# A change to a kernel

A Trainium2 kernel in raw Bass. Each change is traced through the code before it is run; then its result is given, and at the end why.

## The inputs

From the reference program:

~~~python
kernel_name = 'mk_flamingo_gated_d2_seqx_r8_7550d1'
~~~

The reference program's inputs, by name, type and shape:

~~~text
x: float32 [32, 100, 256]
ctx_512: float32 [32, 1444, 64]
g_xattn: float32 [2]
g_ffn: float32 [2]
L0_xattn_Wq: float32 [256, 256]
L0_xattn_Wkv_expand: float32 [512, 64]
L0_xattn_Wout: float32 [256, 256]
L0_ffn_router_w: float32 [8, 256]
L0_ffn_w_gate: float32 [8, 176, 256]
L0_ffn_w_up: float32 [8, 176, 256]
L0_ffn_w_down: float32 [8, 256, 176]
L1_xattn_Wq: float32 [2048, 256]
L1_xattn_w_kc_q: float32 [16, 128, 192]
L1_xattn_w_kc_kv: float32 [16, 128, 64]
L1_xattn_W_qr: float32 [16, 192, 64]
L1_xattn_W_kr: float32 [16, 64, 64]
L1_xattn_Wo: float32 [256, 2048]
L1_ffn_w1: float32 [1024, 256]
L1_ffn_b1: float32 [1024]
L1_ffn_gamma: float32 [1024]
L1_ffn_beta: float32 [1024]
L1_ffn_w2: float32 [256, 1024]
L1_ffn_b2: float32 [256]
~~~

## The kernel

This version passes the check below. Parts that the changes do not touch are left out, as marked.

~~~python
from contextlib import ExitStack
import concourse.bass as bass
from concourse import mybir
F32 = mybir.dt.float32
F32R = mybir.dt.float32r
BF16 = mybir.dt.bfloat16
U32 = mybir.dt.uint32
ALU = mybir.AluOpType
ACT = mybir.ActivationFunctionType
AX = mybir.AxisListType
B, S, D = 32, 100, 256
LK, DL = 1444, 64
# ... lines 13 to 17 left out
H = 16
HD = D // H
E, I = 8, 176
RAW = E * I * KT
IT = E * I // 128
HK, CQ, R = 128, 192, 64
# ... lines 24 to 29 left out
F = 1024
EPS = 1e-5
PRIMED = 1
ROUND = 12582912.0
def keys_of(r):
    return KP if r < 4 else KP - 1
def layernorm_stats(v, x, stats, mv, ve, n, done, at, carrier):
    for j in range(n):
        v.bn_stats(stats[:, j, :], x(j)).then_inc(done, 1)
    v.wait_ge(done, PRIMED + at + n)
    v.sem_inc(carrier, 1)
    for j in range(n):
        v.bn_aggr(mv[:, j, :], stats[:, j, :]).then_inc(done, 1)
    v.wait_ge(done, PRIMED + at + 2 * n)
    v.tensor_scalar(ve[:, 0:n], mv[:, 0:n, 1], EPS, None, ALU.add).then_inc(done, 1)
def phase_load(nc, ctx, sem, io, m):
    loaded, gates = sem("inputs_loaded"), sem("gates_ready")
    with nc.Block() as block:
        @block.sync
        def _(sp):
            sp.dma_start(m.ident[:], io["ident"]).then_inc(loaded, 16)
            sp.dma_start(m.gates[:, 0:2], io["g_xattn"].partition_broadcast(128)).then_inc(loaded, 16)
            sp.dma_start(m.gates[:, 2:4], io["g_ffn"].partition_broadcast(128)).then_inc(loaded, 16)
            sp.wait_ge(loaded, 16 * 3)
        @block.scalar
        def _(a):
            a.wait_ge(loaded, 16 * 3)
            a.activation(m.tg[:], m.gates[:], ACT.Tanh).then_inc(gates, 1)
        @block.vector
        def _(v):
            v.memset(m.mhalf[:], -0.5).then_inc(gates, 1)
            v.wait_ge(loaded, 16 * 3)
            v.tensor_copy(m.identr[:], m.ident[:]).then_inc(gates, 1)
def phase_l0_attention(nc, outer, sem, io, m):
    NQ = 4
    counters = []
    with ExitStack() as ctx:
        sb = lambda n, s, d=F32: ctx.enter_context(nc.sbuf_tensor(n, s, d))
        ps = lambda n, s, d=F32: ctx.enter_context(nc.psum_tensor(n, s, d))
        def count(name):
            counters.append(sem(name))
            return counters[-1]
        wq_raw, wo, wk_raw, wv_raw = m.cvo[:, 0:KT, :], m.cvo[:, KT:2 * KT, :], m.cvo[0:DL, 2 * KT, :], m.cvo[0:DL, 2 * KT + 1, :]
        wq = [sb(f"a_wq{i}", [128, KT, D], F32R) for i in range(2)]
        wk = [sb(f"a_wk{i}", [DL, D], F32R) for i in range(2)]
        wv = [sb(f"a_wv{i}", [DL, D], F32R) for i in range(2)]
        lat = sb("a_lat", [S, B * DL])
        mask_raw = sb("a_mask_raw", [S, S])
        mask = sb("a_mask", [S, 4, S], BF16)
        identb = sb("a_identb", [128, 128], BF16)
        parity = sb("a_parity", [128, 2])
        latg = sb("a_latg", [S, G + 1, DL])
        stats, mv, ve, rstd = sb("a_stats", [S, G, 6]), sb("a_mv", [S, G, 2]), sb("a_ve", [S, G]), sb("a_rstd", [S, G])
        xn = sb("a_xn", [S, G, D])
        xt = [sb(f"a_xt{i}", [128, KT, T], F32R) for i in range(2)]
        latt = [sb(f"a_latt{i}", [DL, T], F32R) for i in range(2)]
        qt = sb("a_qt", [128, KT, T])
        kbd = sb("a_kbd", [128, KT, 2, T])
        va = sb("a_va", [S, G, H, HD + 1])
        mx = sb("a_mx", [S, NQ, 4])
        diff = sb("a_diff", [S, NQ, 4, S])
        prob = sb("a_prob", [S, NQ, 4, S])
        pt = sb("a_pt", [S, 2, 4, S])
        rden = sb("a_rden", [S, H])
        cn = sb("a_cn", [S, D])
        ct = sb("a_ct", [128, KT, S])
        s_ps = ps("a_s_ps", [128, 4, 512])
        p_ps = ps("a_p_ps", [128, 2, 512])
        o_ps = ps("a_o_ps", [128, 512])
        f_ps = ps("a_f_ps", [128, 512])
        w_loaded, w_ready = sem("a_w_loaded"), count("a_w_ready")
        x_first, x_rest, moe_split = sem("a_x_first"), sem("a_x_rest"), count("a_moe_split")
        ln, rstd_ready, xn_ready = count("a_ln"), count("a_rstd_ready"), count("a_xn_ready")
        dense_mm, vec_out, act_out = count("a_dense_mm"), count("a_vec_out"), count("a_act_out")
        split_hi, latg_ready = count("a_split_hi"), count("a_latg_ready")
        mask_done, s_ready, max_ready, diff_ready = count("a_mask_done"), count("a_s_ready"), count("a_max_ready"), count("a_diff_ready")
        prob_ready, pt_ready, pt_copied, pv_done = count("a_prob_ready"), count("a_pt_ready"), count("a_pt_copied"), count("a_pv_done")
        rden_ready, cn_ready, ct_ready, ct_copied = count("a_rden_ready"), count("a_cn_ready"), count("a_ct_ready"), count("a_ct_copied")
        f_ready, x_added = count("a_f_ready"), count("a_x_added")
        NLOAD = 7
        NW = 10
        LATENTS, ROWS0, ROWS1, KEYS0, VALUES0, VALUES1, KEYS1, QUERIES0, QUERIES1 = range(9)
        ND = 9
        VEC_OUT = (LATENTS, ROWS0, ROWS1, KEYS1, QUERIES0, QUERIES1)
        ACT_OUT = (KEYS0, VALUES0, VALUES1)
        def heads(q):
            return [8 * k + 2 * q + e for k in range(KT) for e in range(2)]
        with nc.Block() as block:
            @block.sync
            def _(sp):
                for c in counters:
                    sp.sem_inc(c, PRIMED)
                sp.dma_start(wq_raw, io["L0_WqT"].rearrange("(k p) n -> p k n", p=128)).then_inc(w_loaded, 16)
                sp.dma_start(wk_raw, io["L0_WkvT"][:, 0:D]).then_inc(w_loaded, 16)
                sp.dma_start(wv_raw, io["L0_WkvT"][:, D:2 * D]).then_inc(w_loaded, 16)
                sp.dma_start(wo, io["L0_WoutT"].rearrange("(k p) n -> p k n", p=128)).then_inc(w_loaded, 16)
                sp.dma_start(lat[:].rearrange("s (b d) -> s b d", b=B),
                             io["ctx_512"][:, 0:S, :].rearrange("b s d -> s b d")).then_inc(w_loaded, 16)
                sp.dma_start(mask_raw[:], io["causal"]).then_inc(w_loaded, 16)
                sp.dma_start(parity[:], io["parity"]).then_inc(w_loaded, 16)
                for c in range(4):
                    sp.dma_start(m.x[:, c * 8 * D:(c + 1) * 8 * D].rearrange("s (b d) -> s b d", b=8),
                                 io["x"][c * 8:(c + 1) * 8].rearrange("b s d -> s b d")).then_inc(x_rest if c else x_first, 16)
                for i, n in enumerate(("L0_gateT", "L0_upT", "L0_downT")):
                    w = io[n].rearrange("(k p) n -> p k n", p=128)
                    sp.dma_start(m.moe_raw[i].rearrange("p (k n) -> p k n", k=w.shape[1]), w).then_inc(m.moe_loaded, 16)
                sp.wait_ge(w_loaded, 16 * NLOAD)
                sp.wait_ge(x_first, 16)
                sp.wait_ge(x_rest, 16 * 3)
                sp.wait_ge(m.moe_loaded, 16 * 3)
            @block.gpsimd
            def _(g):
                g.wait_ge(w_loaded, 16 * NLOAD)
                with g.Fori(0, NG) as it:
                    g.wait_ge(dense_mm, PRIMED + it * ND)
                    g.tensor_copy(latg[:, 0:G, :].rearrange("s j d -> s (j d)"), lat[:, bass.ds(it * G * DL, G * DL)]).then_inc(latg_ready, 1)
                    g.wait_ge(ln, PRIMED + (it + 1) * (2 * G + 1))
                    g.tensor_tensor(rstd[:], ve[:], m.mhalf[0:S, 0:G], ALU.pow).then_inc(rstd_ready, 1)
            @block.vector
            def _(v):
                v.wait_ge(w_loaded, 16 * NLOAD)
                for raw, w in ((wq_raw, wq), (wk_raw, wk), (wv_raw, wv)):
                    v.tensor_copy(w[0][:], raw).then_inc(w_ready, 1)
                v.wait_ge(w_ready, PRIMED + 3)
                for raw, w in ((wq_raw, wq), (wk_raw, wk), (wv_raw, wv)):
                    v.tensor_tensor(w[1][:], raw, w[0][:].bitcast(F32), ALU.subtract).then_inc(w_ready, 1)
                v.tensor_copy(mask[:], mask_raw[:].unsqueeze(1).broadcast_to((S, 4, S))).then_inc(w_ready, 1)
                v.memset(va[:, :, :, HD], 1.0).then_inc(w_ready, 1)
                v.memset(latg[:, G, :], 0.0).then_inc(w_ready, 1)
                v.tensor_copy(identb[:], m.ident[:]).then_inc(w_ready, 1)
                v.wait_ge(w_ready, PRIMED + NW)
                def row_stats(it):
                    xg = lambda j: m.x[:, bass.ds((it * G + j) * D, D)]
                    layernorm_stats(v, xg, stats, mv, ve, G, ln, it * (2 * G + 1), m.carrier)
                def normalise_rows(it):
                    xg = lambda j: m.x[:, bass.ds((it * G + j) * D, D)]
                    v.wait_ge(rstd_ready, PRIMED + it + 1)
                    for j in range(G):
                        v.tensor_scalar(xn[:, j, :], xg(j), mv[:, j, 0:1], rstd[:, j:j + 1],
                                        ALU.subtract, ALU.mult).then_inc(xn_ready, 1)
                def evacuate(it, n):
                    v.wait_ge(dense_mm, PRIMED + it * ND + n + 1)
                    src = s_ps[:, n % 4, 0:T]
                    if n in (LATENTS, ROWS0, ROWS1):
                        k = n - ROWS0
                        hi, lo = (latt[0][:], latt[1][:]) if n == LATENTS else (xt[0][:, k, :], xt[1][:, k, :])
                        src = s_ps[0:DL, n % 4, 0:T] if n == LATENTS else src
                        v.tensor_copy(hi, src).then_inc(split_hi, 1)
                        v.wait_ge(split_hi, PRIMED + it * 3 + n + 1)
                        v.tensor_tensor(lo, src, hi.bitcast(F32), ALU.subtract).then_inc(vec_out, 1)
                    elif n == KEYS1:
                        for e in range(2):
                            ins = v.tensor_scalar(kbd[:, 1, e, :], src, parity[:, e:e + 1], None, ALU.mult)
                        ins.then_inc(vec_out, 1)
                    else:
                        v.tensor_copy(qt[:, n - QUERIES0, :], src).then_inc(vec_out, 1)
                def group(it, more):
                    xg = lambda j: m.x[:, bass.ds((it * G + j) * D, D)]
                    def differences(b, q):
                        n = it * G * NQ + b * NQ + q
                        v.wait_ge(s_ready, PRIMED + n + 1)
                        sc = s_ps[0:S, q, 0:4 * S].rearrange("p (h k) -> p h k", h=4)
                        v.tensor_reduce(mx[:, q, :], sc, AX.X, ALU.max).then_inc(max_ready, 1)
                        v.wait_ge(max_ready, PRIMED + n + 1)
                        if b > 0:
                            v.wait_ge(prob_ready, PRIMED + n - NQ + 1)
                        v.tensor_tensor(diff[:, q], sc, mx[:, q, :].unsqueeze(2).broadcast_to((S, 4, S)),
                                        ALU.subtract).then_inc(diff_ready, 1)
                    def normalise(b):
                        nb = it * G + b
                        v.wait_ge(pv_done, PRIMED + (nb + 1) * NQ)
                        o = o_ps[0:S, 0:H * (HD + 1)].rearrange("p (h d) -> p h d", h=H)
                        v.reciprocal(rden[:], o[:, :, HD]).then_inc(rden_ready, 1)
                        v.wait_ge(rden_ready, PRIMED + nb + 1)
                        v.tensor_tensor(cn[:].rearrange("p (h d) -> p h d", h=H), o[:, :, 0:HD],
                                        rden[:].unsqueeze(2).broadcast_to((S, H, HD)), ALU.mult).then_inc(cn_ready, 1)
# ... lines 206 to 208 left out
                    for b in range(G):
# ... lines 210 to 215 left out
                        for q in range(NQ):
# ... lines 217 to 222 left out
                        add_x(G - 2)
                        evacuate(it + 1, KEYS1)
                        normalise(G - 1)
                        evacuate(it + 1, QUERIES0)
                    else:
                        add_x(G - 2)
                        split_moe()
                        normalise(G - 1)
                    add_x(G - 1)
                    if more:
                        evacuate(it + 1, QUERIES1)
                    v.wait_ge(x_added, PRIMED + (it + 1) * G)
                def split_moe():
                    v.wait_ge(m.moe_loaded, 16 * 3)
                    for i, w in enumerate((m.wg, m.wu)):
                        raw = m.moe_raw[i].rearrange("p (k n) -> p k n", k=KT)
                        v.tensor_copy(w[0], raw).then_inc(moe_split, 1)
                        v.wait_ge(moe_split, PRIMED + 2 * i + 1)
                        v.tensor_tensor(w[1], raw, w[0].bitcast(F32), ALU.subtract).then_inc(moe_split, 1)
                v.wait_ge(x_first, 16)
                row_stats(0)
                normalise_rows(0)
                for k in VEC_OUT:
                    evacuate(0, k)
                v.wait_ge(x_rest, 16 * 3)
                with v.Fori(0, NG - 1) as it:
                    group(it, True)
                group(NG - 1, False)
            @block.scalar
            def _(a):
                def evacuate(it, n):
                    a.wait_ge(dense_mm, PRIMED + it * ND + n + 1)
                    a.sem_inc(m.carrier, 1)
                    if n == KEYS0:
                        for e in range(2):
                            ins = a.activation(kbd[:, 0, e, :], s_ps[:, n % 4, 0:T], ACT.Copy, scale=parity[:, e:e + 1])
                    else:
                        for j in range(2):
                            ins = a.activation(va[:, 2 * (n - VALUES0) + j, :, 0:HD],
                                               s_ps[0:S, n % 4, j * D:(j + 1) * D].rearrange("p (h d) -> p h d", h=H), ACT.Copy)
                    ins.then_inc(act_out, 1)
                def group(it, more):
                    def copy_ct(b):
                        a.wait_ge(ct_ready, PRIMED + it * G + b + 1)
                        a.activation(ct[:], f_ps[:, 256:256 + KT * S].rearrange("p (k s) -> p k s", k=KT), ACT.Copy).then_inc(ct_copied, 1)
                    def copy_pt(b, q):
                        n = it * G * NQ + b * NQ + q
                        a.wait_ge(pt_ready, PRIMED + n + 1)
                        if b * NQ + q >= 2:
                            a.wait_ge(pv_done, PRIMED + n - 1)
                        a.activation(pt[:, q % 2], p_ps[0:S, q % 2, 0:4 * S].rearrange("p (h k) -> p h k", h=4),
                                     ACT.Copy).then_inc(pt_copied, 1)
                    for b in range(G):
                        for q in range(NQ):
                            n = it * G * NQ + b * NQ + q
                            a.wait_ge(diff_ready, PRIMED + n + 1)
                            if b > 0:
                                a.wait_ge(pt_ready, PRIMED + n - NQ + 1)
                            a.activation(prob[:, q], diff[:, q], ACT.Exp, scale=HD ** -0.5).then_inc(prob_ready, 1)
                            if q > 0:
                                copy_pt(b, q - 1)
                            if q == 2 and b > 0:
                                copy_ct(b - 1)
                        if b == G - 1 and more:
                            evacuate(it + 1, KEYS0)
                        copy_pt(b, NQ - 1)
                    if more:
                        evacuate(it + 1, VALUES0)
                        evacuate(it + 1, VALUES1)
                    copy_ct(G - 1)
                for k in ACT_OUT:
                    evacuate(0, k)
                with a.Fori(0, NG - 1) as it:
                    group(it, True)
                group(NG - 1, False)
            @block.tensor
            def _(pe):
                pe.wait_ge(w_ready, PRIMED + NW)
                parts = ((0, 0), (0, 1), (1, 0))
                def vec_done(it, n):
# ... lines 303 to 308 stand in the diff
                    elif n - 4 in VEC_OUT:
# ... lines 310 to 315 stand in the diff
                        for j in range(G):
                            mm = pe.transpose(o[:, j * S:(j + 1) * S], latg[:, j:j + 2, :], m.ident[0:S, 0:S])
                    elif n in (ROWS0, ROWS1):
                        k = n - ROWS0
                        if k == 0:
                            pe.wait_ge(xn_ready, PRIMED + (it + 1) * G)
                        for j in range(G):
                            mm = pe.transpose(o[:, j * S:(j + 1) * S], xn[:, j, k * 128:(k + 1) * 128], m.ident[0:S, 0:S])
                    elif n in (KEYS0, KEYS1):
                        k = 0 if n == KEYS0 else 1
                        vec_done(it, LATENTS)
                        for i, (w, x) in enumerate(parts):
                            mm = pe.matmul(o, wk[w][:, k * 128:(k + 1) * 128], latt[x][:], start=(i == 0), stop=(i == 2))
                    elif n in (VALUES0, VALUES1):
                        for j in range(2):
                            cols = slice((2 * (n - VALUES0) + j) * S, (2 * (n - VALUES0) + j + 1) * S)
                            for i, (w, x) in enumerate(parts):
                                mm = pe.matmul(s_ps[0:S, n % 4, j * D:(j + 1) * D], latt[x][:, cols], wv[w][:],
                                               start=(i == 0), stop=(i == 2))
                    else:
                        h = n - QUERIES0
                        vec_done(it, ROWS1)
                        for i, (w, x) in enumerate(parts):
                            for k in range(KT):
                                mm = pe.matmul(o, wq[w][:, k, h * 128:(h + 1) * 128], xt[x][:, k, :],
                                               start=(i == 0 and k == 0), stop=(i == 2 and k == KT - 1))
                    mm.then_inc(dense_mm, 1)
                def place_mask(q):
                    pe.matmul(s_ps[0:S, q, 0:4 * S], identb[0:S, 0:S], mask[:].rearrange("p h k -> p (h k)"),
                              start=True, stop=False, skip_group_check=True).then_inc(mask_done, 1)
                def scores(it, b):
                    pe.wait_ge(mask_done, PRIMED + (it * G + b + 1) * NQ)
                    pe.sem_inc(m.carrier, 1)
                    for k in range(KT):
                        for q in range(NQ):
                            rows = slice(32 * q, 32 * (q + 1))
                            mm = pe.matmul(s_ps[0:S, q, 2 * k * S:2 * (k + 1) * S], qt[rows, k, b * S:(b + 1) * S],
                                           kbd[rows, k, :, b * S:(b + 1) * S], start=False, stop=True, skip_group_check=True)
                            if k == KT - 1:
                                mm.then_inc(s_ready, 1)
                def first_scores(it):
                    act_done(it, VALUES1)
                    place_mask(1)
                    vec_done(it, KEYS1)
                    place_mask(2)
                    vec_done(it, QUERIES0)
                    place_mask(3)
                    vec_done(it, QUERIES1)
                    place_mask(0)
                    scores(it, 0)
                def group(it, more):
                    def turn_out(b):
                        nb = it * G + b
                        pe.wait_ge(cn_ready, PRIMED + nb + 1)
                        pe.wait_ge(x_added, PRIMED + nb)
                        for k in range(KT):
                            mm = pe.transpose(f_ps[:, 256 + k * S:256 + (k + 1) * S], cn[:, k * 128:(k + 1) * 128], m.ident[0:S, 0:S])
                        mm.then_inc(ct_ready, 1)
                    def project_out(b):
                        pe.wait_ge(ct_copied, PRIMED + it * G + b + 1)
                        for k in range(KT):
                            mm = pe.matmul(f_ps[0:S, 0:D], ct[:, k, :], wo[:, k, :], start=(k == 0), stop=(k == KT - 1))
# ... lines 378 to 386 stand in the diff
                    def probs_value(b, q):
                        nb = it * G + b
                        pe.wait_ge(pt_copied, PRIMED + nb * NQ + q + 1)
                        if q == 0:
                            pe.wait_ge(cn_ready, PRIMED + nb)
                            pe.wait_ge(act_out, PRIMED + (it + 1) * len(ACT_OUT))
                        for i, h in enumerate(heads(q)):
                            mm = pe.matmul(o_ps[0:S, h * (HD + 1):(h + 1) * (HD + 1)], pt[:, q % 2, i, :], va[:, b, h, :], start=True, stop=True)
                        mm.then_inc(pv_done, 1)
                    for b in range(G):
                        nb = it * G + b
# ... lines 398 to 403 stand in the diff
                            elif more:
                                dense(it + 1, q)
                            turn_probs(b, q)
                            if q == 2 and b > 0:
                                turn_out(b - 1)
                            if q > 0:
                                probs_value(b, q - 1)
                            if q == 3 and b > 0:
                                project_out(b - 1)
                        if b == G - 1 and more:
                            dense(it + 1, VALUES0)
                        probs_value(b, NQ - 1)
                    if more:
                        dense(it + 1, VALUES1)
                        dense(it + 1, KEYS1)
                    turn_out(G - 1)
                    if more:
                        dense(it + 1, QUERIES0)
                    project_out(G - 1)
                    if more:
                        dense(it + 1, QUERIES1)
                        first_scores(it + 1)
                for k in range(ND):
                    dense(0, k)
                first_scores(0)
                with pe.Fori(0, NG - 1) as it:
                    group(it, True)
                group(NG - 1, False)
def phase_moe(nc, outer, sem, io, m):
    counters = []
    with ExitStack() as ctx:
        sb = lambda n, s, d=F32: ctx.enter_context(nc.sbuf_tensor(n, s, d))
        ps = lambda n, s, d=F32: ctx.enter_context(nc.psum_tensor(n, s, d))
        def count(name):
            counters.append(sem(name))
            return counters[-1]
        RING = 4
        wg, wu = m.wg, m.wu
        wd = [sb(f"b_wd{i}", [128, IT, D], F32R) for i in range(2)]
        wd_raw = m.moe_raw[2].rearrange("p (t n) -> p t n", t=IT)
        wr_raw = sb("b_wr_raw", [128, KT, E])
        wr = [sb(f"b_wr{i}", [128, KT, E], F32R) for i in range(2)]
        expert_raw = m.cvo[0:40].rearrange("p a n -> p (a n)")[:, 0:E * I].rearrange("p (t n) -> p t n", t=IT)
        expert = sb("b_expert", [128, IT, 128], F32R)
        iota8 = sb("b_iota8", [S, E])
        stats, mv, ve, rstd = sb("b_stats", [S, G, 6]), sb("b_mv", [S, G, 2]), sb("b_ve", [S, G]), sb("b_rstd", [S, G])
        xn = sb("b_xn", [S, G, D])
        xt = [sb(f"b_xt{i}", [128, KT, T], F32R) for i in range(2)]
        rmax, rdiff, rexp, rsum, rinv = (sb("b_rmax", [S, G]), sb("b_rdiff", [S, G, E]), sb("b_rexp", [S, G, E]),
                                         sb("b_rsum", [S, G]), sb("b_rinv", [S, G]))
        rprob, top, topi, topf = sb("b_rprob", [S, G, E]), sb("b_top", [S, G, 8]), sb("b_topi", [S, G, 8], U32), sb("b_topf", [S, G, 2])
        wsum, winv, wtop = sb("b_wsum", [S, G]), sb("b_winv", [S, G]), sb("b_wtop", [S, G, 2])
        comb1, comb2, comb = sb("b_comb1", [S, G, E]), sb("b_comb2", [S, G, E]), sb("b_comb", [S, G, E])
        combt = sb("b_combt", [128, T], F32R)
        silu = sb("b_silu", [128, 2, T])
        gated = sb("b_gated", [128, RING, T])
        act = sb("b_act", [128, RING, T])
        act_hi, act_lo = sb("b_act_hi", [128, RING, T], F32R), sb("b_act_lo", [128, RING, T], F32R)
        gu_ps = ps("b_gu_ps", [128, 2, 3, 512])
        y_ps = ps("b_y_ps", [128, 2, 512])
        w_loaded, w_ready = sem("b_w_loaded"), count("b_w_ready")
        ln, rstd_ready, xn_ready = count("b_ln"), count("b_rstd_ready"), count("b_xn_ready")
        xt_ps_ready, split_hi, xt_ready = count("b_xt_ps_ready"), count("b_split_hi"), count("b_xt_ready")
        logits_ready, router, rexp_ready = count("b_logits_ready"), count("b_router"), count("b_rexp_ready")
        combt_ps_ready, combt_hi, combt_ready = count("b_combt_ps_ready"), count("b_combt_hi"), count("b_combt_ready")
        gate_ready, up_ready, spread_ready = count("b_gate_ready"), count("b_up_ready"), count("b_spread_ready")
        silu_ready, gated_ready, act_ready, down_done = count("b_silu_ready"), count("b_gated_ready"), count("b_act_ready"), count("b_down_done")
        w_zero = count("b_w_zero")
        wd_hi_ready, wd_lo_ready = count("b_wd_hi_ready"), count("b_wd_lo_ready")
        hi_ready, lo_ready = count("b_hi_ready"), count("b_lo_ready")
        x_added = count("b_x_added")
        NW = 4
        NR = 11 + 4 * G
        LN_AT = 4
        with nc.Block() as block:
            @block.sync
            def _(sp):
                for c in counters:
                    sp.sem_inc(c, PRIMED)
                sp.dma_start(wr_raw[:], io["L0_routerT"].rearrange("(k p) n -> p k n", p=128)).then_inc(w_loaded, 16)
                sp.dma_start(expert_raw.rearrange("p t n -> p (t n)"), io["expert_rows"]).then_inc(w_loaded, 16)
                sp.dma_start(iota8[:], io["iota8"].partition_broadcast(S)).then_inc(w_loaded, 16)
                sp.wait_ge(w_loaded, 16 * 3)
                sp.wait_ge(wd_lo_ready, PRIMED + 1)
                sp.dma_start(m.wq, io["L1_xattn_Wq"].rearrange("(h k) d -> k h d", k=HK)).then_inc(m.l1_loaded, 16)
                sp.dma_start(m.kcq, io["L1_xattn_w_kc_q"].rearrange("h k q -> k h q")).then_inc(m.l1_loaded, 16)
                for n in range(NG):
                    sp.wait_ge(x_added, PRIMED + (n + 1) * 2)
                    sp.dma_start(io["spill"][n * G:(n + 1) * G].rearrange("b s d -> s b d"),
                                 m.x[:, n * G * D:(n + 1) * G * D].rearrange("s (b d) -> s b d", b=G)).then_inc(m.spilled, 16)
            @block.gpsimd
            def _(g):
                def deviation(it):
                    g.wait_ge(ln, PRIMED + (it + 1) * (2 * G + 1))
                    g.tensor_tensor(rstd[:], ve[:], m.mhalf[0:S, 0:G], ALU.pow).then_inc(rstd_ready, 1)
                def group(it, more):
                    for t in range(IT):
                        g.wait_ge(hi_ready, PRIMED + it * IT + t + 1)
                        g.tensor_tensor(act_lo[:, t % RING, :], act[:, t % RING, :], act_hi[:, t % RING, :].bitcast(F32),
                                        ALU.subtract).then_inc(lo_ready, 1)
                        if t == LN_AT and more:
                            deviation(it + 1)
                g.memset(expert[:].bitcast(F32), 0.0).then_inc(w_zero, 1)
                deviation(0)
# ... lines 508 to 650 left out
            def _(pe):
                parts = ((0, 0), (0, 1), (1, 0))
                def turn_rows(it):
                    pe.wait_ge(xn_ready, PRIMED + (it + 1) * G)
                    for k in range(KT):
                        for j in range(G):
                            mm = pe.transpose(gu_ps[:, 1, k, j * S:(j + 1) * S], xn[:, j, k * 128:(k + 1) * 128], m.ident[0:S, 0:S])
# ... lines 658 to 666 left out
                def group(it, more):
# ... lines 668 to 695 left out
                    for b in range(G):
                        mm = pe.transpose(gu_ps[0:E, 0, 2, b * S:(b + 1) * S], comb[:, b, :], m.ident[0:S, 0:S])
# ... lines 698 to 721 left out
def phase_l1_weights(nc, outer, sem, io, m):
    with ExitStack() as ctx:
        sb = lambda n, s, d=F32: ctx.enter_context(nc.sbuf_tensor(n, s, d))
        ps = lambda n, s, d=F32: ctx.enter_context(nc.psum_tensor(n, s, d))
# ... lines 726 to 783 left out
def phase_l1_attention(nc, outer, sem, io, m):
# ... lines 785 to 788 left out
    NMU = 3 * NMT
# ... lines 790 to 798 left out
    HALFQ, QUART = CQS // 2, CQS // 4
    with ExitStack() as ctx:
        counters = []
        sb = lambda n, s, d=F32: ctx.enter_context(nc.sbuf_tensor(n, s, d))
        ps = lambda n, s, d=F32: ctx.enter_context(nc.psum_tensor(n, s, d))
# ... lines 804 to 830 left out
        s_ps = ps("c_s_ps", [128, 4, 512])
        o_ps = ps("c_o_ps", [128, 512])
        m_ps = ps("c_m_ps", [128, 3, 512])
        wide_banks = lambda i: s_ps[:, 2 * (i % 2):2 * (i % 2) + 2, :]
# ... lines 835 to 881 left out
        UNITS = [*tile_units(range(NC0)), *tile_units(range(NC0, NMT))]
# ... lines 883 to 891 left out
        def last_in(bank, n):
            return next(i for i in range(n - 1, -1, -1) if UNITS[i % NMU][1] == bank)
        def first_in(bank, n):
            return next(i for i in range(n, n + NMU) if UNITS[i % NMU][1] == bank)
# ... lines 896 to 905 left out
        with nc.Block() as block:
# ... lines 907 to 1143 left out
            def _(v):
# ... lines 1145 to 1173 left out
                def reduce_unit(it, n):
                    t, bank, half = UNITS[n % NMU]
                    v.wait_ge(maxs_ready, PRIMED + it * NMG + n + 1)
                    v.tensor_reduce(mpart[:, t, bank:bank + 1], m_ps[:, bank, 0:4 * KP], AX.X, ALU.max, negate=True).then_inc(mpart_ready, 1)
# ... lines 1178 to 1209 left out
                def head(gi, prev):
                    if prev:
                        add_sums(gi * G * CH - 1, CP - 1, gi * NP - 1)
                    for i in range(H):
# ... lines 1214 to 1225 left out
                        if i >= 3 and i % 2 == 1:
                            low_queries(gi, i // 2 - 1, o_ps)
# ... lines 1228 to 1305 left out
            def _(a):
# ... lines 1307 to 1329 left out
                def drain(ch):
                    a.wait_ge(pv_done, PRIMED + (ch + 1) * NT)
                    a.wait_ge(ct_ready, PRIMED + ch)
                    a.activation(onum[:], o_ps[:, 0:HALFQ], ACT.Copy).then_inc(on_ready, 1)
# ... lines 1334 to 1338 left out
                def head(gi, prev):
                    for i in range(H):
                        if i >= 3 and i % 2 == 1:
                            copy_queries(gi, i // 2 - 1, o_ps)
# ... lines 1343 to 1349 left out
                def group(it):
                    a.activation(warm[:], m.ident[0:1, 0:1], ACT.Exp)
                    for u, j, c, q in pairs():
                        ch, k = (it * G + j) * CH + c, keys_of(2 * q)
                        for w in range(2 * u, 2 * u + 2):
                            n = it * NU + w
                            for i in range(2):
# ... lines 1357 to 1363 left out
                                a.activation(p[0:k, w % 4, i * HALFQ:(i + 1) * HALFQ], s_ps[0:k, (2 * w + i) % 4, 0:HALFQ], ACT.Exp).then_inc(exp_ready, 1)
# ... lines 1365 to 1386 left out
            def _(pe):
                def turn_rows(n):
                    pe.wait_ge(xn_ready, PRIMED + (n + 1) * G)
                    for k in range(KT):
                        for j in range(G):
                            mm = pe.transpose(m_ps[:, k, j * S:(j + 1) * S], xa[:, j, k * 128:(k + 1) * 128], m.ident[0:S, 0:S])
                        mm.then_inc(xt_ps_ready, 1)
                def turn_keys(b, j):
                    pe.wait_ge(kva_ready, PRIMED + (b + 1) * 2)
                    pe.sem_inc(m.carrier, 1)
                    for k in range(3):
                        for r in range(4 * k, 4 * k + 4):
                            mm = pe.transpose(m_ps[0:DL, k, (r - 4 * k) * KP:(r - 4 * k + 1) * KP], kva[:, r, :], m.ident[0:KP, 0:KP])
# ... lines 1400 to 1407 left out
                def maxima_unit(it, n):
                    j, k = divmod(n, NMU)
                    t, bank, half = UNITS[k]
# ... lines 1411 to 1425 left out
                    pe.wait_ge(mpart_ready, PRIMED + it * NMG + last_in(bank, n) + 1)
                    pe.matmul(m_ps[:, bank, 0:4 * KP], q1[rows, j, q], kmax[rows, bank // 2 if half == 0 else bank - 1, :],
# ... lines 1428 to 1451 left out
                def head(gi, prev):
# ... lines 1453 to 1462 left out
                    for i in range(H):
                        wide(i)
                        if i >= 3 and i % 2 == 1:
                            absorbed(gi, prev, i // 2 - 1, o_ps)
# ... lines 1467 to 1484 left out
                def group(it, more):
                    def scores(w, j, c, r):
# ... lines 1487 to 1491 left out
                        bank = [s_ps[:, (2 * w + i) % 4, 0:HALFQ] for i in range(2)]
# ... lines 1493 to 1505 left out
                        if r < 2:
                            for i in range(2):
                                pe.matmul(bank[i][0:KP], first[side[i], :], mrow[side[i], c, :], start=True, stop=False, skip_group_check=True)
                        for i in range(2):
                            pe.matmul(bank[i][0:k], k1[j % 2][side[i], keys], q1[side[i], j, q[i]], start=False, stop=False, skip_group_check=True)
                        for i in range(2):
                            pe.matmul(bank[i][0:k], k2[j % 2][side[i], keys], q1[side[i], j, q[i]], start=False, stop=False, skip_group_check=True)
                        for i in range(2):
                            pe.matmul(bank[i][0:k], k1[j % 2][side[i], keys], q2[side[i], j, c, :], start=False, stop=True, skip_group_check=True).then_inc(s_ready, 1)
                    def values(w, j, c, r):
# ... lines 1516 to 1523 left out
                        for i in range(2):
                            mm = pe.matmul(o_ps[i * DL:(i + 1) * DL, 0:HALFQ], val[0:k, j % 2, r, :], p[0:k, w % 4, i * HALFQ:(i + 1) * HALFQ],
# ... lines 1526 to 1573 left out
def phase_l1_ffn(nc, outer, sem, io, m):
# ... lines 1575 to 1580 left out
    with ExitStack() as ctx:
        counters = []
        sb = lambda n, s, d=F32: ctx.enter_context(nc.sbuf_tensor(n, s, d))
        ps = lambda n, s, d=F32: ctx.enter_context(nc.psum_tensor(n, s, d))
# ... lines 1585 to 1628 left out
        with nc.Block() as block:
# ... lines 1630 to 1682 left out
            def _(v):
# ... lines 1684 to 1779 left out
                pre(v.tensor_copy(identb[:], m.ident[:]))
# ... lines 1781 to 1868 left out
def build(nc, io):
    with ExitStack() as outer:
# ... lines 1871 to 1873 left out
        m.ident, m.identr = sb("ident", [128, 128]), sb("identr", [128, 128], F32R)
# ... lines 1875 to 1910 left out
def constants():
    import numpy as np
    c = {}
    c["ident"] = np.eye(128, dtype=np.float32)
    q, k = np.arange(S)[:, None], np.arange(S)[None, :]
    c["causal"] = np.where(k <= q, 0.0, -1e30).astype(np.float32)
    c["parity"] = (np.arange(128)[:, None] // HD % 2 == np.arange(2)[None, :]).astype(np.float32)
# ... lines 1918 to 1965 left out
~~~

## The check

Each version is built for the chip and then run in the instruction-level simulator with its race detector on. The run must end, and the outputs must be finite and agree with the reference within bounds. A version can fail by a data race, a semaphore race, a deadlock, NaN or inf, wrong values, a read of memory that it has not written, or a refusal by the build. The simulator fills memory that was never written with NaN and refuses most reads of bytes that still belong to an earlier tile. The race detector takes semaphore waits and drains, with what follows from them, as order. Queue order serves between TensorE's matmuls and transposes, except in the row-tile case below; on another engine it does not order a compute instruction's write after an earlier compute instruction's read, whatever the distance. It also counts as data races, when nothing orders them, two engines on one PSUM bank and 32-partition quadrant, reads included; two matmuls from different row tiles of one tiling mode into one bank and quadrant; and two Pool instructions in which different Q7 cores both read or both write the same 16 partitions, the cores being counted from each operand's start partition. A wait on an engine's compute instruction covers its earlier compute instructions. Most reads of SBUF or PSUM bytes last written under another tensor's name are refused, padding included.

## Change 1, to the kernel above

~~~diff
--- before.py
+++ after.py
@@ -303,6 +303,8 @@
                     pe.wait_ge(vec_out, PRIMED + it * len(VEC_OUT) + VEC_OUT.index(n) + 1)
                 def act_done(it, n):
                     pe.wait_ge(act_out, PRIMED + it * len(ACT_OUT) + ACT_OUT.index(n) + 1)
+                def keep_busy(bank):
+                    pe.matmul(bank[0:S, 0:D], m.ident[0:S, 0:S], lat[:, 0:D], start=True, stop=True)
                 def dense(it, n):
                     if n < 4:
                         pe.wait_ge(diff_ready, PRIMED if isinstance(it, int) and it == 0 else PRIMED + it * G * NQ - 3 + n)
@@ -310,6 +312,7 @@
                         vec_done(it, n - 4)
                     else:
                         act_done(it, n - 4)
+                    keep_busy(s_ps[:, n % 4, :])
                     o = s_ps[:, n % 4, 0:T]
                     if n == LATENTS:
                         pe.wait_ge(latg_ready, PRIMED + it + 1)
@@ -378,9 +381,10 @@
                         mm.then_inc(f_ready, 1)
                     def turn_probs(b, q):
                         n = it * G * NQ + b * NQ + q
-                        pe.wait_ge(prob_ready, PRIMED + n + 1)
                         if b * NQ + q >= 2:
                             pe.wait_ge(pt_copied, PRIMED + n - 1)
+                        keep_busy(p_ps[:, q % 2, :])
+                        pe.wait_ge(prob_ready, PRIMED + n + 1)
                         for h in range(4):
                             mm = pe.transpose(p_ps[0:S, q % 2, h * S:(h + 1) * S], prob[:, q, h, :], m.ident[0:S, 0:S])
                         mm.then_inc(pt_ready, 1)
@@ -398,6 +402,8 @@
                         for q in range(NQ):
                             if b + 1 < G:
                                 pe.wait_ge(diff_ready, PRIMED + nb * NQ + q + 1)
+                                if q + 1 < NQ:
+                                    keep_busy(s_ps[:, q, :])
                                 place_mask(q)
                                 if q == NQ - 1:
                                     scores(it, b + 1)
~~~

### Trace

1. The hunks, in order:
 - Hunk 1 defines `keep_busy(bank)`: one TensorE matmul of `m.ident[0:S, 0:S]` and `lat[:, 0:D]` into rows 0:100, columns 0:256 of a bank, `start=True, stop=True`, no increment.
 - Hunk 2 calls it in `dense` on `s_ps` bank n % 4, after the reuse wait and before the operand waits.
 - Hunk 3 moves `pt_copied` ahead of `prob_ready` in `turn_probs`, with a call on `p_ps` bank q % 2 between them.
 - Hunk 4 adds a call on `s_ps` bank q before `place_mask(q)`, for q = 0, 1, 2.

2. Operands. Contraction is 100, output 100 partitions by 256 fp32 = 1 KiB, inside one 2 KiB bank. Both inputs are F32 in SBUF from partition 0. Who writes `lat`? The load `sp.dma_start(lat[:]...)` under `w_loaded`. PE first does `pe.wait_ge(w_ready, PRIMED + NW)`, and Vector raises `w_ready` only after `v.wait_ge(w_loaded, 16 * NLOAD)`. All 2048 columns are loaded by then, and no printed line writes `lat` again. `m.ident` comes from the earlier load phase. The reads are of written, finite data.

3. `dense`, first trip, it = 0. For n = 0..3 the banks have no earlier user in this phase. n = 4 (bank 0) waits `vec_out` for LATENTS, raised after both Vector reads of that bank; n = 5 waits ROWS0; n = 6 waits ROWS1; n = 7 waits `act_out` for KEYS0; n = 8 waits VALUES0. The call follows each wait, so no engine still reads the bank.

4. `dense(it+1, q)`, middle trip. With four batches and NQ = 4, the wait is PRIMED + 16(it+1) - 3 + q. For q = 0 that is the 13th difference of the group, the last read of bank 0. q = 3 needs the 16th. The differences follow `s_ready`, so the scores into the bank are complete too. The last group has `more` false and runs no `dense`.

5. Do the dummy's bits or data leak into results? The Trainium skill's PSUM page says `first_mm` clears the bits of the bank and written quadrants, then overwrites. The dense matmuls start with `start=(i == 0)`, those of QUERIES with `start=(i == 0 and k == 0)`, and `place_mask` with `start=True`. An fp32 transpose also sets bits, and these transposes reuse banks whose bits earlier writes already set, so they must overwrite for any trip after the first to be right. Every region later read (0:T, 0:2D, 0:4*S) is fully rewritten. No dummy value survives.

6. Row tiles. The dummy and all the transposes contract over 100 rows: the full-height mode. KEYS and VALUES contract over DL = 64 from partition 0, in the dummy's bank with no wait between. Is that across row tiles? The stated bank conflict needs different row tiles of one tiling mode; here the modes differ and both tiles start at row 0. The TensorE page says matmuls start and end in program order. The original puts a `mask_done` wait between 100-row masks and 32-row scores, but those scores include tiles at rows 32, 64 and 96. Nothing printed makes 64-row work at row 0 a different tile, yet the Trainium skill does not say how two modes are ordered. This remains the open risk.

7. `turn_probs`. For b*NQ + q >= 2, `pt_copied` at PRIMED + n - 1 shows copy n - 2 finished, the last reader of that `p_ps` bank. For b = 0, q = 0 or 1 of a later group there is no such wait, and `prob_ready` now comes after the call. Is the old read finished? In the previous group `probs_value(G-1, NQ-1)` waited for `pt_copied` through PRIMED + nb*NQ + 4, covering both banks. PE order closes it. The transposes still wait for `prob_ready`.

8. Can swapping the waits deadlock? Nothing between them increments, and both were needed before the same transposes. Scalar's copy n - 2 needs only an earlier `pt_ready` and `pv_done`. The set of waits is unchanged.

9. Hunk 4. At b = 0, q = 0 the wait is `diff_ready` PRIMED + nb*4 + 1: the maximum and difference have read bank 0, after its scores completed. The dummy and the mask both contract over 100 rows, so queue order serves, and the scores still wait on `mask_done`.

10. Weighing. Engine conflicts, reuse, accumulation and waits close. The riskiest access is the 100-row dummy before 64-row KEYS and VALUES matmuls; same start row, different mode and in-order matmuls favour acceptance. If it fails, a data race there would come first. The forecast is a pass, with moderate confidence.

Verdict before the run: it passes the check (chance of passing: 57 in 100).

### Result

The version passed the check. It also gave the right result on a Trainium2 chip.

## Why change 1 passed

A near version failed with a data race:

~~~text
PsumBankConflict: PSUM bank conflict (core 0): DVE READ(a_o_ps) and the earlier PE WRITE(a_o_ps) both use PSUM bank 6, partitions 0-31, and nothing orders them: the earlier instruction is PE instruction #114 and engine DVE is only synchronized with PE instructions through #106.
Prior Instruction I-1085 :  PE Matmult out=[dt.float32@a_o_ps_set+272:[[512, 100], [1, 240]]] in=[dt.float32@a_lat_set+272:[[2048, 100], [1, 240]], dt.float32@ident_set:[[128, 100], [1, 100]]] start_tensor_calc=True stop_tensor_calc=True tile_size=(128, 128) tile_position=(0, 0) 
[cut]
~~~

From that version to this one (the hunks that bear on the fault; one other is left out):

~~~diff
--- before.py
+++ after.py
@@ -305,4 +304,6 @@
                 def act_done(it, n):
                     pe.wait_ge(act_out, PRIMED + it * len(ACT_OUT) + ACT_OUT.index(n) + 1)
+                def keep_busy(bank):
+                    pe.matmul(bank[0:S, 0:D], m.ident[0:S, 0:S], lat[:, 0:D], start=True, stop=True)
                 def dense(it, n):
                     if n < 4:
@@ -312,4 +313,5 @@
                     else:
                         act_done(it, n - 4)
+                    keep_busy(s_ps[:, n % 4, :])
                     o = s_ps[:, n % 4, 0:T]
                     if n == LATENTS:
@@ -342,6 +344,4 @@
                                                start=(i == 0 and k == 0), stop=(i == 2 and k == KT - 1))
                     mm.then_inc(dense_mm, 1)
-                def keep_busy():
-                    pe.matmul(o_ps[0:S, FREE:512], m.ident[0:S, 0:S], lat[:, FREE:512], start=True, stop=True)
                 def place_mask(q):
                     pe.matmul(s_ps[0:S, q, 0:4 * S], identb[0:S, 0:S], mask[:].rearrange("p h k -> p (h k)"),
@@ -382,7 +382,8 @@
                     def turn_probs(b, q):
                         n = it * G * NQ + b * NQ + q
-                        pe.wait_ge(prob_ready, PRIMED + n + 1)
                         if b * NQ + q >= 2:
                             pe.wait_ge(pt_copied, PRIMED + n - 1)
+                        keep_busy(p_ps[:, q % 2, :])
+                        pe.wait_ge(prob_ready, PRIMED + n + 1)
                         for h in range(4):
                             mm = pe.transpose(p_ps[0:S, q % 2, h * S:(h + 1) * S], prob[:, q, h, :], m.ident[0:S, 0:S])
@@ -400,7 +401,8 @@
                         nb = it * G + b
                         for q in range(NQ):
-                            keep_busy()
                             if b + 1 < G:
                                 pe.wait_ge(diff_ready, PRIMED + nb * NQ + q + 1)
+                                if q + 1 < NQ:
+                                    keep_busy(s_ps[:, q, :])
                                 place_mask(q)
                                 if q == NQ - 1:
@@ -408,7 +410,5 @@
                             elif more:
                                 dense(it + 1, q)
-                                keep_busy()
                             turn_probs(b, q)
-                            keep_busy()
                             if q == 2 and b > 0:
                                 turn_out(b - 1)
@@ -422,16 +422,11 @@
                     if more:
                         dense(it + 1, VALUES1)
-                        keep_busy()
                         dense(it + 1, KEYS1)
-                        keep_busy()
                     turn_out(G - 1)
                     if more:
-                        keep_busy()
                         dense(it + 1, QUERIES0)
                     project_out(G - 1)
                     if more:
-                        keep_busy()
                         dense(it + 1, QUERIES1)
-                        keep_busy()
                         first_scores(it + 1)
                 for k in range(ND):
~~~

The risky accesses are the dummy writes into banks that other engines read. Each whose bank has an earlier reader in this phase now sits behind a wait that frees it. In `dense`, `diff_ready`, `vec_done` or `act_done` precedes `keep_busy(s_ps[:, n % 4, :])`. In `turn_probs`, `pt_copied` at `PRIMED + n - 1` covers copy n - 2, the last reader of that bank; at a later group's first two units the previous group's `probs_value` waits cover it through PE order. Before `place_mask(q)`, `diff_ready` covers Vector's reads. Each dummy is then overwritten by the bank's next work.

The near version wrote `o_ps[0:S, FREE:512]`, with no reader wait and no increment. Its message names PE #114 writing bank 6 at column 272 and a DVE read of `a_o_ps` ordered only through PE #106. The reader is likely `normalise`, which waits `pv_done`; a dummy issued after those products is not covered. Columns 272 to 511 are disjoint from the products' 0 to 271, but the check's rule and the Trainium skill's PSUM page both count conflicts by bank and quadrant. The kernel protects `o_ps` with `cn_ready` in `probs_value`, which those dummies bypassed. The passing version puts no dummy in `o_ps`.

The trace in hindsight. The forecast was right. Steps 3, 4, 7 and 9 decided it, by finding, for each dummy whose bank has an earlier reader in this phase, the wait that frees it; their counts hold on recount, with 16 units a group and the 13th difference for q = 0. Two statements are false. The first is step 8's "needs only an earlier `pt_ready` and `pv_done`". On Scalar's in-order queue the copy of quarter 0, 1 or 2 also stands behind the next quarter's Exp, which waits `diff_ready`. The absence of a deadlock still holds. The second is step 6's "with no wait between", which is true of VALUES only: for KEYS, `vec_done(it, LATENTS)` stands between the dummy and the matmuls, although that wait does not cover the dummy. Step 6's doubt about 100-row and 64-row matmuls in one bank is settled for the checker; the chip run gave the right result but does not establish a general rule.

To carry over. When filler matmuls are added to keep TensorE busy, check that each one's PSUM bank and quadrant, not just its columns, is behind a wait on that bank's last reader and that the next user overwrites what it leaves.
